# A change to a kernel

A Trainium2 kernel in raw Bass for eight cores. Each change is traced through the code before it is run; then its result is given, and at the end why.

## The inputs

The reference program's inputs, by name, type and shape, before any split over the cores:

~~~text
L0_attn_hidden_states: float32 [1, 2048, 128]
L0_attn_Wq: float32 [128, 128]
L0_attn_bq: float32 [128]
L0_attn_Wk: float32 [128, 128]
L0_attn_bk: float32 [128]
L0_attn_Wv: float32 [128, 128]
L0_attn_bv: float32 [128]
L0_attn_Wo: float32 [128, 128]
L0_attn_bo: float32 [128]
L0_attn_rel_W: float32 [3, 256]
L0_attn_rel_b: float32 [3]
L0_attn_logical_bias: float32 [16, 3]
L0_attn_gate_W: float32 [16, 128]
L0_attn_gate_b: float32 [16]
L0_ffn_Wr1: float32 [128, 64]
L0_ffn_br1: float32 [64]
L0_ffn_ln_scale: float32 [64]
L0_ffn_ln_bias: float32 [64]
L0_ffn_Wr2: float32 [64, 8]
L0_ffn_br2: float32 [8]
L0_ffn_W1: float32 [8, 128, 1024]
L0_ffn_b1: float32 [8, 1024]
L0_ffn_W2: float32 [8, 512, 128]
L0_ffn_b2: float32 [8, 128]
~~~

## The kernel

This version passes the check below. Parts that the changes do not touch are left out, as marked.

~~~python
from contextlib import ExitStack
from dataclasses import dataclass
import concourse.bass as bass
from concourse import mybir
F32 = mybir.dt.float32
F16 = mybir.dt.float16
I32 = mybir.dt.int32
ALU = mybir.AluOpType
ACT = mybir.ActivationFunctionType
AX_X = mybir.AxisListType.X
P = 128
NCORES = 8
S, D = 2048, 128
H, HD = 16, 8
# ... lines 15 to 17 left out
NS = 512
FC = S // NS
CT = NS // P
GROUPS, SIDES, GH = 4, 2, 2
SIDE = P // SIDES
PIECE = GH * HD
LOW_QUERIES, SHIFT_ROW, LOW_KEYS = PIECE, 2 * PIECE, 3 * PIECE
SHIFT_ROWS = 2 * GH
SHIFT_UNIT = 32.0
UQ = P // GH
UNITS = OWN // UQ
# ... lines 29 to 35 left out
HALVES = 2
# ... lines 37 to 39 left out
VG, VH = 4, 2
VP = H // VH
VW = VH * HD + 1
# ... lines 43 to 50 left out
FIRST = [("ident", P), ("wkC", D), ("bkC", 1), ("wqS", GROUPS * P),
         ("bqS", GROUPS), ("qmask", 1), ("zmask", GH), ("relI", 3), ("relJ", 3), ("gateT", 2 * H), ("relb", 3),
         ("gateb", H), ("gateb2", HPS), ("bias", 3 * BH)]
LATER = [("wvT", D), ("woT", GH * D), ("bv", VP * HD), ("bo", D), ("diag", IB), ("wr1", R1), ("br1", R1), ("lns", R1), ("lnb", R1),
         ("wr2", E), ("br2", E), ("b2", D), ("before", E * E), ("b1", E * 2 * FT)]
AT, n = {}, 0
for _name, _w in FIRST + LATER:
    AT[_name] = slice(n, n + _w)
# ... lines 59 to 62 left out
def build(nc, x, consts, w1, w2, out):
# ... lines 64 to 66 left out
    with ctx:
        def sb(name, shape, dt, c=ctx):
            return c.enter_context(nc.sbuf_tensor(name, shape, dt))
        def sem(name, c=ctx):
            return c.enter_context(nc.semaphore(name))
        psS = ctx.enter_context(nc.psum_tensor("psS", [P, 2, 2 * NS], F32))
        psO = ctx.enter_context(nc.psum_tensor("psO", [P, NS], F32))
        psM = ctx.enter_context(nc.psum_tensor("psM", [P, 2, NS], F32))
        psX = ctx.enter_context(nc.psum_tensor("psX", [P, NS], F32))
        banks = [psS[:, 0, 0:NS], psS[:, 0, NS:], psS[:, 1, 0:NS], psS[:, 1, NS:],
                 psO[:, :], psM[:, 0, :], psM[:, 1, :], psX[:, :]]
# ... lines 78 to 108 left out
def variance_and_bits(nc, dve, done, eps, g, t):
    variance_with_eps(nc, done, eps, g, slice(t, t + 1))
# ... lines 111 to 137 left out
def layer(nc, sb, sem, g):
    C, xs, banks, cst = g["C"], g["xs"], g["banks"], g["cst"]
    psS, psO, psM, psX = g["psS"], g["psO"], g["psM"], g["psX"]
    stats, mv, rstd, offset = g["stats"], g["mv"], g["rstd"], g["offset"]
    p_dram, a_dram, w1, w2, out = g["p_dram"], g["a_dram"], g["w1"], g["w2"], g["out"]
    with ExitStack() as ctx:
# ... lines 144 to 147 left out
        V = sb("V", [P, T, H // VH, VW], F32, ctx)
# ... lines 149 to 151 left out
        zm = sb("zm", [P, GH], F16, ctx)
        qum = sb("qum", [P, GROUPS, OWN], F16, ctx)
        qud = sb("qud", [P, GROUPS, OWN], F16, ctx)
        qb = sb("qb", [P, UNITS, GROUPS, GH, UQ], F16, ctx)
# ... lines 156 to 182 left out
        osb = sb("osb", [P, VH * P], F32, ctx)
        den = sb("den", [P, VH, VG], F32, ctx)
        att = sb("att", [P, VP, HD], F32, ctx)
        attT = sb("attT", [VP * HD, GH, P], F32, ctx)
# ... lines 187 to 209 left out
        names = ["first", "later", "bn", "rs", "xn", "xn_act", "tr", "xt", "kc", "kh", "kl", "units", "w_small", "w_q",
# ... lines 211 to 213 left out
                 "exps", "av", "osb", "o_ps", "den", "att", "attb", "aT_ps", "aT", "y_ps", "bo", "y", "st",
# ... lines 215 to 220 left out
        for half in range(HALVES):
            s[f"k_in{half}"] = sem(f"a_k_in{half}", ctx)
            for w in range(P // UQ):
                for v in range(SIDES):
                    s[f"st_in{half}{w}{v}"] = sem(f"a_st_in{half}{w}{v}", ctx)
                    if half:
                        s[f"st_late{half}{w}{v}"] = sem(f"a_st_late{half}{w}{v}", ctx)
        for w in range(P // UQ):
# ... lines 229 to 233 left out
        UB = UQ // IB // SIDES
        ST_INS = 16 * 2
        QSCALE = float(HD) ** -0.5
# ... lines 237 to 248 left out
        def cols(c):
            return slice(c * NS, (c + 1) * NS)
        def unit(n):
            return divmod(n, P // UQ)
        def relation_sums(t, c):
            half, at = divmod(c, FC // HALVES)
            return prob[:, t, half, :, at * NS:(at + 1) * NS]
# ... lines 256 to 259 left out
        WHOLE = slice(0, CW)
        QUARTERS = (slice(0, NS), slice(NS, CW))
        def place(t, c, cols=None):
            return 2 * (0 if (t, c) == (0, 0) else 3 + c if t == 1 else 1 + QUARTERS.index(cols))
        max_banks = (psM[:, 0, :], psM[:, 1, :], psX[:, :])
# ... lines 265 to 268 left out
        with nc.Block() as block:
            @block.sync
            def _(sp):
# ... lines 272 to 275 left out
                def stack_keys(half):
                    sp.wait_ge(s["kl"], 2 * (half + 1))
                    here = slice(half * CW, (half + 1) * CW)
                    for first, part in ((0, kh), (LOW_QUERIES, kh), (LOW_KEYS, kl)):
                        for v in range(SIDES):
                            sp.dma_start(kst[v * SIDE + first:v * SIDE + first + PIECE, :, here],
                                         part[v * SIDE:(v + 1) * SIDE, here]).then_inc(s[f"k_in{half}"], 16)
                def stack_probabilities(t, c, cols=WHOLE, landed="st_in"):
# ... lines 284 to 286 left out
                    if (t, c) == (0, 1):
                        for half in range(HALVES):
                            sp.wait_ge(s[f"k_in{half}"], K_INS)
# ... lines 290 to 294 left out
                    for w in range(P // UQ):
                        mine = slice(w * UQ, (w + 1) * UQ)
                        sp.dma_start(p_dram[k, mine, :, cols], pp[mine, k % 2, :, cols]).then_inc(s[f"p_out{w}"], 16)
                    for w in range(P // UQ):
                        mine = slice(w * UQ, (w + 1) * UQ)
# ... lines 300 to 311 left out
                    for v in range(SIDES):
                        sp.wait_ge(s[f"{landed}{c}{P // UQ - 1}{v}"], ST_INS * (t + 1))
# ... lines 314 to 327 left out
                def load_w1(e):
# ... lines 329 to 337 left out
                    for half in range(2):
                        if half:
                            sp.wait_ge(s[f"w1_in{e % 2}"], 16 * (2 * (e // 2) + 1))
                        here = slice(half * F, (half + 1) * F)
# ... lines 342 to 358 left out
            def _(pool):
# ... lines 360 to 365 left out
                nc.gpsimd.tensor_tensor(wnat[:, 0:2], C("relI")[:, 0:2], C("relI")[:, 2:3].to_broadcast([P, 2]),
                                        ALU.subtract).then_inc(s["w_nat"], 1)
                nc.gpsimd.tensor_copy(wnat[:, 2:], C("gateT")).then_inc(s["w_nat"], 1)
                nc.gpsimd.tensor_tensor(drb[:, :], C("relb")[:, 0:2], C("relb")[:, 2:3].to_broadcast([P, 2]),
                                        ALU.subtract).then_inc(s["w_nat"], 1)
                J = C("relJ")
                nc.gpsimd.tensor_tensor(dJ[:, 0:2], J[:, 0:2], J[:, 2:3].to_broadcast([P, 2]), ALU.subtract).then_inc(s["w_small"], 1)
                nc.gpsimd.tensor_tensor(dJ[:, 2:3], J[:, 1:2], J[:, 0:1], ALU.subtract).then_inc(s["w_small"], 1)
                L = C("bias").rearrange("p (r h) -> p r h", h=BH)
                nc.gpsimd.tensor_tensor(dL[:, 0:2, :], L[:, 0:2, :], L[:, 2:3, :].to_broadcast([P, 2, BH]),
# ... lines 376 to 386 left out
                nc.gpsimd.memset(V[:, :, :, VW - 1:VW], 1.0).then_inc(s["v_ones"], 1)
# ... lines 388 to 390 left out
                def diagonal(n):
                    t, w = unit(n)
                    blocks = slice(n * UB, (n + 1) * UB)
                    rows = slice(w * UB * H, (w + 1) * UB * H)
                    nc.gpsimd.tensor_tensor(
                        acur[:, t, rows, :],
                        ast[:, blocks, :].rearrange("p b (h a) -> p (b h) a", a=1).to_broadcast([P, UB * H, IB]),
                        diag[:, :].rearrange("p (a i) -> p a i", a=1).to_broadcast([P, UB * H, IB]),
# ... lines 399 to 412 left out
                def highs(t, c):
                    for w in range(P // UQ):
# ... lines 415 to 418 left out
                def queries(n):
                    full = [P, GROUPS, GH, UQ]
                    mine = qud[:, :, n * UQ:(n + 1) * UQ]
                    nc.gpsimd.tensor_tensor(qb[:, n], mine.rearrange("p g (a i) -> p g a i", a=1).to_broadcast(full),
                                            zm[:, :].rearrange("p (a z b) -> p a z b", a=1, b=1).to_broadcast(full),
# ... lines 424 to 428 left out
                for r in range(2):
                    nc.gpsimd.tensor_tensor(gated[:, :, r, :], gate, dL[:, r:r + 1, 0:H].to_broadcast([P, QT, H]),
                                            ALU.mult).then_inc(s["gate"], 1)
                nc.gpsimd.tensor_tensor(gtop[:, :, :], gate2, dL[:, 2:3, H:].to_broadcast([P, UNITS, HPS]),
                                        ALU.mult).then_inc(s["gate"], 1)
                pool.wait_ge(s["gate"], 3)
                for t in range(QT):
                    twice = gated[:, t, :, :].rearrange("p r (a h) -> p r a h", a=1).to_broadcast([P, 2, 2, H])
                    nc.gpsimd.tensor_copy(gparts[:, 0, t], twice).then_inc(s["gparts"], 1)
                for t in range(QT):
                    twice = gated[:, t, :, :].rearrange("p r (a h) -> p r a h", a=1).to_broadcast([P, 2, 2, H])
# ... lines 440 to 459 left out
                nc.gpsimd.tensor_tensor(xs[:, 0:QT, :], xs[:, 0:QT, :],
                                        C("bo").rearrange("p (a d) -> p a d", a=1).to_broadcast([P, QT, D]),
# ... lines 462 to 486 left out
            def _(act):
                act.dma_start(cst[:, 0:N_FIRST], g["consts"][:, 0:N_FIRST]).then_inc(s["first"], 16)
                act.preload_act_table_set("natural_log_exp_and_others")
                def root(c):
                    rough_root(nc, act, s["rs"], g, slice(CT * c, CT * (c + 1)), ROOT_STEPS * c)
                def normalize(c):
                    act.wait_ge(s["rs"], ROOT_STEPS * (c + 1))
                    for t in range(CT * c + ON_DVE, CT * (c + 1)):
                        nc.scalar.activation(xn[:, t, :], xs[:, t, :], ACT.Identity, bias=offset[:, t:t + 1],
                                             scale=rstd[:, t:t + 1]).then_inc(s["xn_act"], 1)
# ... lines 497 to 529 left out
                def probabilities(t, c, cols=WHOLE):
                    for step in (logarithm, probability, highs):
                        for r in range(2):
                            step(t, c, r, cols)
                def values(c):
                    act.wait_ge(s["v_ps"], c + 1)
                    nc.scalar.copy(V[:, CT * c:CT * (c + 1), :, 0:VW - 1],
                                   banks[VALUES[c % 2]].rearrange("p (t g n) -> p t g n", t=CT, g=H // VH)).then_inc(s["v"], 1)
                root(0)
                normalize(0)
                root(1)
                tokens(0)
                normalize(1)
# ... lines 543 to 545 left out
                normalize(2)
                root(3)
                normalize(3)
# ... lines 549 to 570 left out
                def top_columns(n):
# ... lines 572 to 574 left out
                    for z in range(GH):
                        half = slice(z * UQ, (z + 1) * UQ)
                        nc.scalar.activation(
                            shpad[half, :, :].rearrange("p g (v r) -> p g v r", v=SIDES)[:, :, :, SHIFT_ROW + GH + z],
                            gtop[half, n, :].rearrange("p (g v) -> p g v", v=SIDES), ACT.Copy,
                            scale=-1.0).then_inc(s["sh_top"], 1)
                def shift_rows(n):
# ... lines 582 to 584 left out
                    nc.scalar.activation(qb[row:row + SHIFT_ROWS, n].rearrange("p g z i -> p (g z i)"),
                                         psX[row:row + SHIFT_ROWS, :], ACT.Copy,
# ... lines 587 to 598 left out
                def copy_outputs(n):
# ... lines 600 to 602 left out
                    nc.scalar.copy(osb[:, :], psO[:, 0:VH * P]).then_inc(s["osb"], 1)
                def copy_transposed(n):
                    t, w = unit(n)
                    act.wait_ge(s["aT_ps"], n + 1)
                    if n >= 2 and w == 0:
                        act.wait_ge(s["y_ps"], t)
                    nc.scalar.copy(attT[:, :, w * UQ:(w + 1) * UQ],
                                   psX[0:VP * HD, 2 * P:3 * P].rearrange("p (z i) -> p z i", z=GH)).then_inc(s["aT"], 1)
                def copy_tokens(t):
                    act.wait_ge(s["xt2_ps"], t + 1)
                    nc.scalar.copy(xT2[:, t, :], banks[ROUTE[t]][:, 0:P]).then_inc(s["xt2"], 1)
                    act.wait_ge(s["xt2"], t + 1)
                    nc.scalar.copy(xp[:, 0, t, :], xT2[:, t, :]).then_inc(s["x_hi"], 1)
                def column_root(roots):
                    rough_root(nc, act, s[roots], g, slice(0, 1))
                def router_gelu(t):
                    if t == 0:
                        act.wait_ge(s["h0"], 9)
                        nc.scalar.activation(hu[:, :], hu[:, :], ACT.Exp, scale=-2.0 * GELU_SCALE).then_inc(s["gelu_exp"], 1)
                    else:
                        act.wait_ge(s["h1"], 6)
                        nc.scalar.activation(hg[:, 1, :], hr[:, 1, :], ACT.Gelu_apprx_tanh).then_inc(s["hg1"], 1)
                def copy_hidden(t):
                    act.wait_ge(s["hT_ps"], t + 1)
                    nc.scalar.copy(hT[:, t, :], banks[ROUTE[t]][0:R1, 2 * P:3 * P]).then_inc(s["hT"], 1)
                def sigmoid(t):
                    act.wait_ge(s[f"r{t}"], 10)
                    f, scale = ((ACT.Exp, -1.0), (ACT.Tanh, 0.5))[t]
                    nc.scalar.activation(apart[:, t, :], apart[:, t, :], f, scale=scale).then_inc(s["sig"], 1)
                def gelu(n):
                    t, e, ft, _ = hidden(n)
                    act.wait_ge(s["x2ps"], n + 1)
                    if n == 0:
                        act.wait_ge(s["b1_sc"], 2)
                    if n >= PACE:
                        act.wait_ge(s["hd"], n - PACE + 1)
                    nc.scalar.activation(G[:, n % PACE, :], banks[X2_BANKS[n % PACE]][:, 0:P], ACT.Gelu_apprx_tanh,
                                         bias=b1s[:, e, FT + ft:FT + ft + 1], scale=1.0 / WSCALE).then_inc(s["gl"], 1)
                shift_rows(0)
                top_columns(1)
                pieces = [(step, 1, c, r) for c in range(HALVES) for step in (logarithm, probability) for r in range(2)]
                beside = dict(zip((2, 4, 6, 8, 10, 12, 14, 17), pieces))
                beside.update({ROUTE_AT["copy_tokens"]: (copy_tokens, 0), ROUTE_AT["router_gelu"]: (router_gelu, 0),
                               ROUTE_AT["copy_hidden"]: (copy_hidden, 0), ROUTE_AT["sigmoid"]: (sigmoid, 0),
                               ROUTE_AT["token_statistics"] + 1: (column_root, "rs0"),
                               ROUTE_AT["router_statistics"] + 1: (column_root, "hrs0")})
                for k in range(STEPS):
                    n, j = divmod(k, T)
                    exps(k)
                    if n > 0 and j == 0:
# ... lines 653 to 665 stand in the diff
                          LAST_AT["router_gelu"]: router_gelu, LAST_AT["copy_hidden"]: copy_hidden,
                          LAST_AT["sigmoid"]: sigmoid}
                for n in range(HIDDEN):
                    gelu(n)
                    if n in beside:
                        beside[n](UNITS - 1 if n == LAST_AT["copy_transposed"] else QT - 1)
            @block.vector
            def _(dve):
                def statistics(c):
                    dve.wait_ge(s[f"x{c}"], 16)
                    tiles = range(CT * c, CT * (c + 1))
                    for t in tiles:
                        nc.vector.bn_stats(stats[:, t, :], xs[:, t, :]).then_inc(s["bn"], 1)
                    for i, t in enumerate(tiles):
                        dve.wait_ge(s["bn"], 2 * CT * c + i + 1)
                        nc.vector.bn_aggr(mv[:, t, :], stats[:, t, :]).then_inc(s["bn"], 1)
                    if c > 0:
                        dve.wait_ge(s["rs"], ROOT_STEPS * (c - 1) + 1)
                    dve.wait_ge(s["bn"], 2 * CT * (c + 1))
                    return slice(CT * c, CT * (c + 1))
                def normalize(c):
                    tiles = slice(CT * c, CT * (c + 1))
                    dve.wait_ge(s["rs"], ROOT_STEPS * c + 6)
                    nc.vector.scalar_tensor_tensor(offset[:, tiles], mv[:, tiles, 0], -1.0, rstd[:, tiles], ALU.mult,
                                                   ALU.mult).then_inc(s["rs"], 1)
                    for t in range(CT * c, CT * c + ON_DVE):
                        nc.vector.tensor_scalar(xn[:, t, :], xs[:, t, :], mv[:, t, 0:1], rstd[:, t:t + 1],
                                                ALU.subtract, ALU.mult).then_inc(s["xn"], 1)
                def root(c):
                    newton_root(nc, dve, s["rs"], g, slice(CT * c, CT * (c + 1)), ROOT_STEPS * c)
                def low_keys(c):
                    dve.wait_ge(s["kh"], c + 1)
                    nc.vector.scalar_tensor_tensor(kl[:, cols(c)], banks[KEYS[c]], C("bkC"), kh[:, cols(c)], ALU.add,
                                                   ALU.subtract).then_inc(s["kl"], 1)
                tiles = statistics(0)
                variance_with_eps(nc, s["rs"], LN_EPS, g, tiles)
                for c in range(FC):
                    if c + 1 < FC:
                        tiles = statistics(c + 1)
                    if c == 3:
                        low_keys(0)
                    root(c)
                    normalize(c)
                    if c + 1 < FC:
                        variance_with_eps(nc, s["rs"], LN_EPS, g, tiles)
                low_keys(1)
                dve.wait_ge(s["w_small"], 4)
                nc.vector.scalar_tensor_tensor(dL[:, 2, :], dL[:, 0, :], 0.0, dL[:, 1, :], ALU.max, ALU.max).then_inc(s["w_top"], 1)
# ... lines 714 to 716 left out
                nc.vector.tensor_tensor(alpha[:, :, :], nat[:, :, 0:2],
                                        drb[:, :].rearrange("p (a n) -> p a n", a=1).to_broadcast([P, QT, 2]),
                                        ALU.add).then_inc(s["nat"], 1)
                nc.vector.tensor_tensor(gate, nat[:, :, 2:],
                                        C("gateb").rearrange("p (a n) -> p a n", a=1).to_broadcast([P, QT, H]),
                                        ALU.add).then_inc(s["nat"], 1)
                nat2 = banks[NATURAL][:, P:P + UNITS * HPS].rearrange("p (n h) -> p n h", n=UNITS)
                nc.vector.tensor_tensor(gate2, nat2,
                                        C("gateb2").rearrange("p (a n) -> p a n", a=1).to_broadcast([P, UNITS, HPS]),
                                        ALU.add).then_inc(s["nat"], 1)
                dve.wait_ge(s["nat"], 1)
                nc.vector.tensor_scalar(turn[:, :, 0:2], alpha[:, :, :], -1.0, None, ALU.mult).then_inc(s["turn"], 1)
                nc.vector.tensor_tensor(turn[:, :, 2], alpha[:, :, 1], alpha[:, :, 0], ALU.subtract).then_inc(s["turn"], 1)
                nc.vector.tensor_tensor(turn[:, :, 3], alpha[:, :, 0], alpha[:, :, 1], ALU.subtract).then_inc(s["turn"], 1)
                for gr in range(GROUPS):
                    dve.wait_ge(s["qum"], gr // 2 * 2 + 2)
                    nc.vector.scalar_tensor_tensor(qud[:, gr, :], banks[OWN_QUERIES[gr // 2]][:, gr % 2 * OWN:(gr % 2 + 1) * OWN],
                                                   bqs[:, gr:gr + 1], qum[:, gr, :], ALU.add,
                                                   ALU.subtract).then_inc(s["qud"], 1)
                def sums(c):
                    dve.wait_ge(s["ex"], EXPS * c + 4)
                    a = relation_sums(0, c)
                    nc.vector.tensor_tensor(a, a, ex[:, 0, c % 2, :, :], ALU.add).then_inc(s["add0"], 1)
                    dve.wait_ge(s["add0"], c + 1)
                    nc.vector.tensor_scalar(a, a, CAP, None, ALU.min).then_inc(s["sum0"], 1)
                def cap(c):
                    dve.wait_ge(s["add_last"], c - FC // HALVES + 1)
                    a = relation_sums(0, c)
                    nc.vector.tensor_scalar(a, a, CAP, None, ALU.min).then_inc(s["sum0"], 1)
                def maxima(lo, hi):
                    for m in range(lo, min(hi, MAXS)):
                        dve.wait_ge(s["mxs"], m + 1)
                        nc.vector.reduce_max(mx[:, m:m + 1], psM[:, m % 2, :], AX_X).then_inc(s["mxused"], 1)
                def maximum(job):
                    if job.first:
                        dve.wait_ge(s["sh"], GH * job.unit)
                    dve.wait_ge(s["mxs"], job.done)
                    nc.vector.reduce_max(mx[:, job.m:job.m + 1], max_banks[job.bank], AX_X).then_inc(s["mxused"], 1)
                def shift(n):
                    dve.wait_ge(s["mxused"], MAXS * (n + 1))
                    dve.wait_ge(s["zero_sh"], 1)
                    if n > 0:
                        dve.wait_ge(s["sh_ps"], n)
                    for z in range(GH):
                        half = slice(z * UQ, (z + 1) * UQ)
                        nc.vector.tensor_reduce(
                            shpad[half, :, :].rearrange("p g (v r) -> p g v r", v=SIDES)[:, :, :, SHIFT_ROW + z],
                            mx[half, :].rearrange("p (c g v) -> p g v c", c=FC, v=SIDES), AX_X, ALU.max,
                            negate=True).then_inc(s["sh"], 1)
                def shift_rows(n):
                    dve.wait_ge(s["sh_ps"], n + 1)
                    dve.wait_ge(s["qb"], n + 1)
# ... lines 769 to 790 stand in the diff
                    nc.vector.tensor_tensor(xs[:, t, :], xs[:, t, :], psX[:, 3 * P:], ALU.add).then_inc(s["y"], 1)
                    dve.wait_ge(s["y"], t + 1)
                    nc.vector.bn_stats(stats[:, t, :], xs[:, t, :]).then_inc(s["st"], 1)
                def token_statistics(t):
                    dve.wait_ge(s["st"], t + 1)
                    nc.vector.bn_aggr(mv[:, t, :], stats[:, t, :]).then_inc(s[f"ag{t}"], 1)
                    dve.wait_ge(s[f"ag{t}"], 1)
                    if t == 0:
                        variance_with_eps(nc, s["rs0"], LN_EPS, g, slice(0, 1))
                    else:
                        variance_and_bits(nc, dve, s[f"rs{t}"], LN_EPS, g, t)
                def token_root(t):
                    guess_root(nc, dve, s[f"rs{t}"], g, t)
                def normalize_tokens(t):
                    dve.wait_ge(s[f"rs{t}"], ROOTED_STEPS[t])
                    nc.vector.tensor_scalar(xn2[:, t, :], xs[:, t, :], mv[:, t, 0:1], rstd[:, t:t + 1],
                                            ALU.subtract, ALU.mult).then_inc(s["xn2"], 1)
                def low_tokens(t):
                    dve.wait_ge(s["x_hi"], t + 1)
                    nc.vector.tensor_tensor(xp[:, 1, t, :], xT2[:, t, :], xp[:, 0, t, :], ALU.subtract).then_inc(s["x_lo"], 1)
                def router_statistics(t):
                    dve.wait_ge(s["h_ps"], t + 1)
                    done = s[f"h{t}"]
                    nc.vector.tensor_tensor(hr[:, t, :], banks[ROUTE[t]][:, P:P + R1], C("br1"), ALU.add).then_inc(done, 1)
                    dve.wait_ge(done, 1)
                    nc.vector.bn_stats(stats[:, t, :], hr[:, t, :]).then_inc(done, 1)
                    dve.wait_ge(done, 2)
                    dve.wait_ge(s["xn2"], t + 1)
                    nc.vector.bn_aggr(mv[:, t, :], stats[:, t, :]).then_inc(done, 1)
                def router_variance(t):
                    dve.wait_ge(s[f"h{t}"], 3)
                    if t == 0:
                        variance_with_eps(nc, s["hrs0"], ROUTER_EPS, g, slice(0, 1))
                    else:
                        variance_and_bits(nc, dve, s[f"hrs{t}"], ROUTER_EPS, g, t)
                def router_root(t):
                    guess_root(nc, dve, s[f"hrs{t}"], g, t)
                def normalize_router(t):
                    done, h = s[f"h{t}"], hr[:, t, :]
                    dve.wait_ge(s[f"hrs{t}"], ROOTED_STEPS[t])
                    nc.vector.tensor_scalar(h, h, mv[:, t, 0:1], rstd[:, t:t + 1], ALU.subtract, ALU.mult).then_inc(done, 1)
                    dve.wait_ge(done, 4)
                    nc.vector.tensor_tensor(h, h, C("lns"), ALU.mult).then_inc(done, 1)
                    dve.wait_ge(done, 5)
                    nc.vector.tensor_tensor(h, h, C("lnb"), ALU.add).then_inc(done, 1)
                def before_gelu():
                    done, h = s["h0"], hr[:, 0, :]
# ... lines 838 to 843 left out
                def after_gelu():
# ... lines 845 to 848 left out
                    nc.vector.reciprocal(hu[:, :], hu[:, :]).then_inc(done, 1)
                    dve.wait_ge(done, 11)
                    nc.vector.tensor_tensor(hg[:, 0, :], hr[:, 0, :], hu[:, :], ALU.mult).then_inc(s["hg0"], 1)
                def rank(t):
# ... lines 853 to 858 left out
                    mine = l.rearrange("p (e a) -> p e a", a=1).to_broadcast([P, E, E])
                    other = l.rearrange("p (a e) -> p a e", a=1).to_broadcast([P, E, E])
# ... lines 861 to 866 left out
                    nc.vector.tensor_tensor(flat(same), flat(same), C("before"), ALU.mult).then_inc(done, 1)
# ... lines 868 to 877 left out
                def compare(t):
# ... lines 879 to 882 left out
                    nc.vector.scalar_tensor_tensor(apart[:, t, :], l, 2.0, row[:, t:t + 1].to_broadcast([P, E]), ALU.mult,
                                                   ALU.subtract).then_inc(done, 1)
                def weigh(t):
                    done, a = s[f"r{t}"], apart[:, t, :]
                    dve.wait_ge(s["sig"], t + 1)
                    if t == 0:
                        nc.vector.tensor_scalar(a, a, 1.0, CAP, ALU.add, ALU.min).then_inc(done, 1)
                        dve.wait_ge(done, 11)
                        nc.vector.reciprocal(a, a).then_inc(done, 1)
# ... lines 892 to 898 left out
                    dve.wait_ge(s["wT_ps"], t + 1)
                    nc.vector.tensor_copy(wtT[:, t, :], banks[ROUTE[t]][0:E, 0:P]).then_inc(s["wT"], 1)
                def add_b2(t):
                    dve.wait_ge(s["b2_ps"], t + 1)
                    if t > 0:
                        dve.wait_ge(s["acc"], B2_BEFORE)
                    nc.vector.tensor_tensor(xs[:, t, :], xs[:, t, :], banks[ROUTE[t]][:, 2 * P:3 * P], ALU.add).then_inc(s["b2_in"], 1)
                def gated_hidden(n):
                    t, e, ft, to = hidden(n)
                    dve.wait_ge(s["x1ps"], n + 1)
                    dve.wait_ge(s["gl"], n + 1)
                    if ft == 0 and to >= 2:
                        dve.wait_ge(s["yps"], to - 1)
                    nc.vector.scalar_tensor_tensor(hid[:, to % 2, ft, :], banks[X1_BANKS[n % PACE]][:, 0:P],
                                                   b1s[:, e, ft:ft + 1], G[:, n % PACE, :], ALU.add,
                                                   ALU.mult).then_inc(s["hd"], 1)
                def gather(to):
                    t, e = divmod(to, E)
                    dve.wait_ge(s["yps"], to + 1)
                    if e == 0:
                        dve.wait_ge(s["wd"], t + 1)
                    if to in (0, B2_BEFORE):
                        dve.wait_ge(s["b2_in"], t + 1)
                    else:
                        dve.wait_ge(s["acc"], to)
                    nc.vector.scalar_tensor_tensor(xs[:, t, :], banks[SUM_BANK][:, 0:P], down_wts[:, t, e:e + 1], xs[:, t, :],
                                                   ALU.mult, ALU.add).then_inc(s["acc"], 1)
                sums(0)
                low_keys(2)
                low_keys(3)
                maxima(0, 2)
                sums(1)
                maxima(2, CAP_AT[0])
                cap(2)
                maxima(CAP_AT[0], CAP_AT[1])
                cap(3)
                maxima(CAP_AT[1], MAXS)
                shift(0)
                shift_rows(0)
                dve.wait_ge(s["v"], FC)
                nc.vector.memset(psO[:, :], 0.0).then_inc(s["zero_o"], 1)
                for k in range(STEPS):
                    n, j = divmod(k, T)
                    if n + 1 < UNITS and j == SHIFT_AT:
                        shift(n + 1)
                    for job in MAXIMA_AT[k]:
                        maximum(job)
# ... lines 946 to 952 stand in the diff
                        token_statistics(0)
                    if k == ROUTE_AT["token_root"]:
                        improve_column(nc, dve, s["rs0"], g, 0)
                    if k == ROUTE_AT["normalize_tokens"]:
                        normalize_tokens(0)
                    if k == ROUTE_AT["low_tokens"]:
                        low_tokens(0)
                    if k == ROUTE_AT["router_statistics"]:
                        router_statistics(0)
                        router_variance(0)
                    if k == ROUTE_AT["normalize_router"]:
                        improve_column(nc, dve, s["hrs0"], g, 0)
                        normalize_router(0)
                        before_gelu()
                    if k == ROUTE_AT["after_gelu"]:
                        after_gelu()
                    if k == ROUTE_AT["rank"]:
                        rank(0)
                        count(0)
                        choose(0)
                        compare(0)
                    if k == ROUTE_AT["weigh"]:
                        weigh(0)
                copy_weights(0)
                add_b2(0)
                last = QT - 1
                beside = {LAST_AT["residual"]: residual, LAST_AT["token_statistics"]: token_statistics,
                          LAST_AT["token_root"]: token_root, LAST_AT["normalize_tokens"]: normalize_tokens,
                          LAST_AT["low_tokens"]: low_tokens, LAST_AT["router_statistics"]: router_statistics,
                          LAST_AT["router_variance"]: router_variance, LAST_AT["router_root"]: router_root,
                          LAST_AT["normalize_router"]: normalize_router, LAST_AT["rank"]: rank, LAST_AT["count"]: count,
                          LAST_AT["choose"]: choose, LAST_AT["compare"]: compare, LAST_AT["weigh"]: weigh,
                          LAST_AT["copy_weights"]: copy_weights, LAST_AT["add_b2"]: add_b2}
                for n in range(HIDDEN):
                    t, e, ft, to = hidden(n)
                    gated_hidden(n)
                    if n == LAST_AT["normalize"]:
                        normalize(UNITS - 1)
                    if n in beside:
                        beside[n](last)
                    if ft == FT - 2 and to > 0:
                        gather(to - 1)
                gather(QT * E - 1)
            @block.tensor
            def _(pe):
                pe.wait_ge(s["first"], 16)
                def tokens(c):
# ... lines 1000 to 1012 left out
                def natural():
# ... lines 1014 to 1017 left out
                    for n in range(UNITS):
                        for z in range(GH):
                            ins = nc.tensor.matmul(banks[NATURAL][z * UQ:(z + 1) * UQ, P + n * HPS:P + (n + 1) * HPS],
                                                   xT[:, n * UQ:(n + 1) * UQ],
# ... lines 1022 to 1047 left out
                def max_product(n, m, out):
                    c, gr, v = max_of(m)
                    side = slice(v * SIDE, (v + 1) * SIDE)
# ... lines 1051 to 1067 left out
                def shift_transpose(n):
# ... lines 1069 to 1071 left out
                    pe.wait_ge(s["sh"], GH * (n + 1))
                    pe.wait_ge(s["sh_top"], GH * (n + 1))
                    for gr in range(GROUPS):
                        ins = nc.tensor.transpose(psX[:, gr * P:(gr + 1) * P], shpad[:, gr, :], C("ident"))
# ... lines 1076 to 1078 left out
                def bias(k, block, v, own):
# ... lines 1080 to 1083 left out
                    side, b, at = slice(rows * SIDE, rows * SIDE + ROWS), w * UB + block, (SIDES * block + rows) * IB
# ... lines 1085 to 1116 left out
                def product(k, gr, v):
                    n, j = divmod(k, T)
                    side = slice(v * SIDE, (v + 1) * SIDE)
# ... lines 1120 to 1149 left out
                def times_v(k):
# ... lines 1151 to 1154 left out
                    for a in range(VP // VG):
                        for r in range(VG):
                            at = a * VG + r
                            ins = nc.tensor.matmul(psO[32 * r:32 * r + VW, a * P:(a + 1) * P], V[:, j, at, :],
# ... lines 1159 to 1161 left out
                def outputs(n):
# ... lines 1163 to 1165 left out
                    for a in range(VP // VG):
                        ins = nc.tensor.transpose(psX[:, a * P:(a + 1) * P], osb[:, a * P:(a + 1) * P], C("ident"))
                    ins.then_inc(s["o_ps"], 1)
                def out_transpose(n):
                    pe.wait_ge(s["attb"], n + 1)
                    nc.tensor.transpose(psX[0:VP * HD, 2 * P:3 * P], att[:, :, :].rearrange("p h d -> p (h d)"),
                                        C("ident")).then_inc(s["aT_ps"], 1)
                def out_project(t):
                    pe.wait_ge(s["aT"], 2 * (t + 1))
                    wo = C("woT").rearrange("p (z d) -> p z d", z=GH)
                    for z in range(GH):
                        ins = nc.tensor.matmul(psX[:, 3 * P:], attT[:, z, :], wo[0:VP * HD, z, :], start=z == 0, stop=z == GH - 1)
# ... lines 1178 to 1200 left out
                def up(n):
# ... lines 1202 to 1210 left out
                    for half, done, used, bank in ((1, "x2ps", "gl", X2_BANKS[n % PACE]), (0, "x1ps", "hd", X1_BANKS[n % PACE])):
                        if n >= PACE:
                            pe.wait_ge(s[used], n - PACE + 1)
                        here = slice(half * F + ft * P, half * F + (ft + 1) * P)
# ... lines 1215 to 1282 left out
                beside = {ROUTE_AT["transpose_tokens"]: transpose_tokens, ROUTE_AT["router_hidden"]: router_hidden,
                          ROUTE_AT["transpose_hidden"]: transpose_hidden, ROUTE_AT["router_logits"]: router_logits}
                for k in range(STEPS):
# ... lines 1286 to 1293 left out
                            own_biases(k)
                        products(k)
                        if k == 0:
                            other_biases(0)
                        for job in jobs[:SIDES]:
                            maximum(job)
                        jobs = jobs[SIDES:]
                    if k == 2:
                        pe.wait_ge(s["zero_o"], 1)
                    if k > 1:
                        times_v(k - 2)
                    for job in jobs:
                        maximum(job)
                    if n > 0 and j == OUTPUTS_AT:
                        outputs(n - 1)
                    if n > 0 and j == OUT_TRANSPOSE_AT:
                        out_transpose(n - 1)
                    if n > 0 and n % 2 == 0 and j == PROJECT_AT:
                        out_project(n // 2 - 1)
                    if n + 1 < UNITS and j == SHIFT_AT:
                        shift_transpose(n + 1)
                    if k in beside:
                        beside[k](0)
                other_biases(STEPS - 1)
                times_v(STEPS - 2)
                up(0)
                times_v(STEPS - 1)
                transpose_weights(0)
                up(1)
                weighted_b2(0)
                outputs(UNITS - 1)
                beside = {LAST_AT["out_transpose"]: out_transpose, LAST_AT["out_project"]: out_project,
                          LAST_AT["transpose_tokens"]: transpose_tokens, LAST_AT["router_hidden"]: router_hidden,
                          LAST_AT["transpose_hidden"]: transpose_hidden, LAST_AT["router_logits"]: router_logits,
                          LAST_AT["transpose_weights"]: transpose_weights, LAST_AT["weighted_b2"]: weighted_b2}
                for n in range(2, HIDDEN):
                    t, e, ft, to = hidden(n)
                    up(n)
                    if to > 0:
                        for part in DOWN_AT[ft]:
                            down(to - 1, part)
                    if n in beside:
                        beside[n](UNITS - 1 if n == LAST_AT["out_transpose"] else QT - 1)
                for part in range(FT):
                    down(QT * E - 1, part)
def x_view(x):
    return x.rearrange("(t p) d -> p t d", p=P)
# ... lines 1341 to 1347 stand in the diff
@dataclass
class Maximum:
    unit: int
    m: int
    bank: int
    first: bool
    free: int
    done: int
def maxima_jobs():
    at, done, used = [[] for _ in range(STEPS)], MAXS, [MAXS - 1, MAXS, 0]
    for n in range(1, UNITS):
        begin = 0 if n == 1 else T * (n - 2) + SHIFT_AT
        lone = LONE_AT if n == 1 else ()
        pairs = PAIRS - len(lone) // SIDES
        for p in range(pairs):
            k = begin + p
            places = [(SIDES * p + v, v) for v in (1, 0)]
            if k in lone:
                places.append((SIDES * pairs + lone.index(k), THIRD))
            for m, bank in places:
                done += 1
                at[k].append(Maximum(n, m, bank, not at[k] and p == 0, used[bank], done))
# ... lines 1370 to 1376 stand in the diff
LAST_AT = {"normalize": 1, "out_transpose": 4, "copy_transposed": 4, "out_project": 5, "residual": 5, "token_statistics": 6,
           "token_root": 7, "normalize_tokens": 13, "transpose_tokens": 15, "copy_tokens": 15, "low_tokens": 16,
           "router_hidden": 17, "router_statistics": 17, "router_variance": 18, "router_root": 19, "normalize_router": 25,
           "router_gelu": 27, "transpose_hidden": 29, "copy_hidden": 29, "router_logits": 31, "rank": 31, "count": 32,
           "choose": 33, "compare": 34, "sigmoid": 36, "weigh": 37, "transpose_weights": 40, "copy_weights": 40,
           "weighted_b2": 43, "add_b2": 43}
CAP_AT = (18, 26)
WARM = (1, 3, 4, 0)
B2_BEFORE = (LAST_AT["add_b2"] - 2) // FT
DOWN_AT = ((), (0, 1), (2, 3), ())
_NAMES = ["attn_Wq", "attn_bq", "attn_Wk", "attn_bk", "attn_Wv", "attn_bv", "attn_Wo", "attn_bo", "attn_rel_W",
          "attn_rel_b", "attn_logical_bias", "attn_gate_W", "attn_gate_b", "ffn_Wr1", "ffn_br1", "ffn_ln_scale",
          "ffn_ln_bias", "ffn_Wr2", "ffn_br2", "ffn_b1", "ffn_b2"]
def kernel(**inputs):
    import numpy as np
    import concourse.bacc as bacc
    from concourse.bass_utils import run_bass_kernel_spmd
    g = {n: np.asarray(inputs["L0_" + n]) for n in _NAMES}
    packed = np.zeros((P, N_CONST), np.float32)
    def put(name, a):
        packed[:, AT[name]] = a
    put("wvT", g["attn_Wv"].T)
    def by_tile(a):
        return a.reshape(SIDES, GROUPS, GH, HD, -1)
    put("wkC", by_tile(g["attn_Wk"]).transpose(0, 2, 3, 1, 4).reshape(D, D).T)
    put("bkC", by_tile(g["attn_bk"]).transpose(0, 2, 3, 1, 4).reshape(D, 1))
    wo = g["attn_Wo"].T.reshape(VP, GH, HD, D).transpose(0, 2, 1, 3)
    packed[:VP * HD, AT["woT"]] = wo.reshape(VP * HD, GH * D)
    def by_side(a):
        return a.reshape(SIDES, GROUPS, GH, -1).transpose(2, 1, 0, 3)
    gate_w = by_side(g["attn_gate_W"]).reshape(H, D)
    put("gateT", np.concatenate([g["attn_gate_W"], gate_w]).T)
    put("relI", g["attn_rel_W"][:, :D].T)
    put("relJ", g["attn_rel_W"][:, D:].T)
    wq = by_tile(g["attn_Wq"]).reshape(SIDES, GROUPS, PIECE, D).transpose(1, 0, 2, 3)
    bq = by_tile(g["attn_bq"]).reshape(SIDES, GROUPS, PIECE, 1).transpose(1, 0, 2, 3)
    wq_rows = np.zeros((GROUPS, SIDES, 4, PIECE, D), np.float32)
    bq_rows = np.zeros((GROUPS, SIDES, 4, PIECE, 1), np.float32)
    for piece in (0, 1, 3):
        wq_rows[:, :, piece] = wq
        bq_rows[:, :, piece] = bq
    put("wqS", wq_rows.reshape(GROUPS * P, D).T)
    put("bqS", bq_rows.reshape(GROUPS, P).T)
    low = np.zeros((SIDES, 4, PIECE), np.float32)
    low[:, 1] = 1
    put("qmask", low.reshape(P, 1))
    put("zmask", np.tile(np.repeat(np.eye(GH, dtype=np.float32), HD, axis=0), (P // PIECE, 1)))
    put("gateb2", np.repeat(by_side(g["attn_gate_b"]).reshape(GH, HPS), UQ, axis=0))
    bias = g["attn_logical_bias"]
    sides = np.repeat(by_side(bias).reshape(GH, HPS, 3).transpose(0, 2, 1), UQ, axis=0)
    put("bias", np.concatenate([np.broadcast_to(bias.T, (P, 3, H)), sides], 2).reshape(P, -1))
    bv = g["attn_bv"].reshape(VP, GH, HD).transpose(1, 0, 2)
    put("bv", np.repeat(bv.reshape(GH, VP * HD), UQ, axis=0))
# ... lines 1430 to 1453 left out
~~~

## The check

Each version is built for the chip and then run in the instruction-level simulator with its race detector on. The run must end, and the outputs must be finite and agree with the reference within bounds. A version can fail by a data race, a semaphore race, a deadlock, NaN or inf, wrong values, a read of memory that it has not written, or a refusal by the build. The simulator fills memory that was never written with NaN and refuses most reads of bytes that still belong to an earlier tile.

## Change 1, to the kernel above

~~~diff
--- before.py
+++ after.py
@@ -653,13 +653,13 @@
                         copy_outputs(n - 1)
                     if n > 0 and j == OUT_TRANSPOSE_AT - 1:
                         copy_transposed(n - 1)
-                    if k in beside:
-                        step, *which = beside[k]
-                        step(*which)
                     if j == SHIFT_AT and n + 1 < UNITS:
                         shift_rows(n + 1)
                         if n + 2 < UNITS:
                             top_columns(n + 2)
+                    if k in beside:
+                        step, *which = beside[k]
+                        step(*which)
                 act.preload_act_table_set("gelu_apprx_tanh_and_others")
                 copy_outputs(UNITS - 1)
                 beside = {LAST_AT["copy_transposed"]: copy_transposed, LAST_AT["copy_tokens"]: copy_tokens,
@@ -769,22 +769,29 @@
                     nc.vector.tensor_scalar(qb[SHIFT_ROW:SHIFT_ROW + SHIFT_ROWS, n].rearrange("p g z i -> p (g z i)"),
                                             psX[SHIFT_ROW:SHIFT_ROW + SHIFT_ROWS, :], 1.0 / SHIFT_UNIT, None,
                                             ALU.mult).then_inc(s["shrow"], 1)
-                def normalize(n):
+                def output_sums(n):
                     dve.wait_ge(s["o_ps"], n + 1)
                     if n > 0:
                         dve.wait_ge(s["aT_ps"], n)
+                    sums_of = psX[:, 0:VH * P].rearrange("p (a r w) -> p a r w", a=VP // VG, r=VG)[:, :, :, VW - 1]
+                    nc.vector.reciprocal(den[:, :, :], sums_of).then_inc(s["den"], 1)
+                def divide(n, z):
+                    dve.wait_ge(s["den"], n + 1)
                     v = psX[:, 0:VH * P].rearrange("p (a r w) -> p a r w", a=VP // VG, r=VG)
-                    nc.vector.reciprocal(den[:, :, :], v[:, :, :, VW - 1]).then_inc(s["den"], 1)
-                    dve.wait_ge(s["den"], n + 1)
-                    for z in range(GH):
-                        half = slice(z * UQ, (z + 1) * UQ)
-                        nc.vector.tensor_tensor(att[half, :, :].rearrange("p (a r) d -> p a r d", a=VP // VG),
-                                                v[half, :, :, z * HD:(z + 1) * HD],
-                                                den[half, :, :].rearrange("p a (r b) -> p a r b", b=1)
-                                                .to_broadcast([UQ, VP // VG, VG, HD]), ALU.mult).then_inc(s["att"], 1)
+                    half = slice(z * UQ, (z + 1) * UQ)
+                    nc.vector.tensor_tensor(att[half, :, :].rearrange("p (a r) d -> p a r d", a=VP // VG),
+                                            v[half, :, :, z * HD:(z + 1) * HD],
+                                            den[half, :, :].rearrange("p a (r b) -> p a r b", b=1)
+                                            .to_broadcast([UQ, VP // VG, VG, HD]), ALU.mult).then_inc(s["att"], 1)
+                def add_bv(n):
                     dve.wait_ge(s["att"], GH * (n + 1))
                     a = att[:, :, :].rearrange("p h d -> p (h d)")
                     nc.vector.tensor_tensor(a, a, C("bv"), ALU.add).then_inc(s["attb"], 1)
+                def normalize(n):
+                    output_sums(n)
+                    for z in range(GH):
+                        divide(n, z)
+                    add_bv(n)
                 def residual(t):
                     dve.wait_ge(s["y_ps"], t + 1)
                     dve.wait_ge(s["bo"], 1)
@@ -946,7 +953,11 @@
                     if n + 1 < UNITS and j == SHIFT_AT:
                         shift_rows(n + 1)
                     if n > 0 and j == OUTPUTS_AT:
-                        normalize(n - 1)
+                        output_sums(n - 1)
+                    if n > 0 and OUTPUTS_AT < j <= OUTPUTS_AT + GH:
+                        divide(n - 1, j - OUTPUTS_AT - 1)
+                    if n > 0 and j == OUTPUTS_AT + GH + 1:
+                        add_bv(n - 1)
                     if n > 0 and n % 2 == 0 and j == PROJECT_AT:
                         residual(n // 2 - 1)
                     if k == ROUTE_AT["token_statistics"]:
@@ -1341,7 +1352,7 @@
 def max_of(m):
     c, rest = divmod(m, SIDES * GROUPS)
     return c, rest // SIDES, rest % SIDES
-OUTPUTS_AT, OUT_TRANSPOSE_AT, PROJECT_AT = 2, 4, 6
+OUTPUTS_AT, OUT_TRANSPOSE_AT, PROJECT_AT = 2, 6, 8
 SHIFT_AT = 14
 LONE_AT = (3, 6, 9, 12)
 THIRD = 2
@@ -1370,7 +1381,7 @@
                 used[bank] = done
     return at
 MAXIMA_AT = maxima_jobs()
-ROUTE_AT = {"token_statistics": 39, "token_root": 41, "normalize_tokens": 46, "transpose_tokens": 49, "copy_tokens": 49,
+ROUTE_AT = {"token_statistics": 41, "token_root": 43, "normalize_tokens": 46, "transpose_tokens": 49, "copy_tokens": 49,
             "low_tokens": 50, "router_hidden": 51, "router_statistics": 51, "normalize_router": 53, "router_gelu": 57,
             "after_gelu": 57, "transpose_hidden": 60, "copy_hidden": 60, "router_logits": 61, "rank": 61, "sigmoid": 63,
             "weigh": 63}
~~~

### Trace

1. Hunks in order.
 - ACT loop: the `beside[k]` step moves below `shift_rows(n + 1)` and `top_columns(n + 2)`. Touches ACT issue order at k with j == 14.
 - DVE helpers: `normalize` is split into `output_sums` (waits `o_ps`, `aT_ps`; psX to `den`), `divide(n, z)` (waits `den`; psX and `den` to half of `att`), and `add_bv` (waits `att`, increments `attb`). `normalize` calls all of them.
 - DVE loop: the parts run at j = 2, 3 and 4, 5.
 - Constants: `OUT_TRANSPOSE_AT` 4 to 6, `PROJECT_AT` 6 to 8.
 - `ROUTE_AT`: `token_statistics` 39 to 41, `token_root` 41 to 43.

2. Sizes. T = 2048/128 = 16. `OWN` is in a left-out line; 2048/8 = 256 rows fits QT = 2 and the `ROUTE_AT` keys up to 63, so UNITS = 4 and STEPS = 64. MAXS = 4·2·4 = 32.

3. ACT reorder. `beside` keys are 2, 4, ..., 14, 17, 42, 49, 52, 57, 60, 63. Those with j == 14 are only k = 14 (30, 46 and 62 are absent). There `probability(1, 1, 0)` now follows `shift_rows(1)` and `top_columns(2)`. Does `shift_rows(1)` need anything that only this piece releases? It needs `sh_ps`, from PE `shift_transpose(1)`, which waits for `sh` from DVE `shift(1)` at k = 14. That needs `mxused` 64. Unit 1 uses 14 pairs at k = 0..13 plus 4 lone jobs at 3, 6, 9, 12, which makes 32, so DVE has them all. It also needs `qb` from Pool `queries(1)`. Could Pool sit in `highs(1, 1)` first? The last `probability` piece, c = 1, r = 1, runs at k = 17, after ACT's `shift_rows(1)` in both orders. A Pool order that put both relations before `queries(1)` would already block the passing kernel. A wait for r = 0 alone before `queries(1)` would lie in the left-out lines 399 to 459; nothing printed shows one.

4. Other users of the delayed piece: it concerns t = 1, whose probabilities serve units 2 and 3 (k from 32). The order of pieces among themselves stays, so counts on their semaphores stay. `shpad` and `qb` are not touched by the printed piece arguments. No printed cycle appears.

5. `den` by hand. Unit 0: at k = 18 `output_sums(0)` waits `o_ps` 1, and the reciprocal brings `den` to 1. At k = 19 `divide(0, 0)` waits `den` 1; at k = 20 `divide(0, 1)` does too, giving `att` 2. At k = 21 `add_bv(0)` waits `GH * 1` = 2 and gives `attb` 1. Unit 2: k = 50 to 53, `den` 3, `att` 6, `attb` 3. Unit 3: `normalize(3)` in the tail gives `den` 4, `att` 8, `attb` 4. Every part runs once per unit; j reaches 5 in every trip, so none is skipped.

6. Overwriting `att` and `den`. `divide` lost its own `aT_ps` wait; is `att` still read by the earlier transpose? `dve.wait_ge(s["aT_ps"], n)` stands in `output_sums`, earlier on the same queue, so it holds the later divides as well. That transpose waited for `attb` n, which itself followed `att` 2n, so the earlier divides had finished reading `den`. Both overwrites are closed by that line. In the reciprocal's operand, `sums_of` is the same psX view and column 16 as before.

7. psX stays live longer: k = 16n+2 to 16n+4. Who may write that bank meanwhile? The Trainium skill's PSUM page makes any two engines in one bank and quadrant collide even at other columns. PE writers:
 - `out_transpose`, now at j = 6, opens with `pe.wait_ge(s["attb"], n + 1)`, after both divides.
 - `out_project` waits for `aT`, later still.
 - `shift_transpose` at j = 14 waits for `sh`, incremented by DVE after the divides in its strict queue.
 - `maximum` with bank `THIRD` exists only at k = 3, 6, 9, 12, before any output.
 ACT readers: `copy_transposed` waits for `aT_ps`; its `shift_rows` waits for `sh_ps`.

8. One more possible user: `banks[ROUTE[0]]`, and `ROUTE` is left out. PE `router_hidden` at k = 51 now has `divide(2, 0)` and `divide(2, 1)` at DVE k = 51 and 52 beside it, while `low_tokens` at 50 comes before them. Were `ROUTE[0]` psX, an `x_lo` wait would no longer cover the divides. Printed evidence points elsewhere: unit 3's maxima take k = 30 to 45, which leaves psM free before `transpose_tokens` at 49, and in the tail `weighted_b2(0)` is followed at once by PE `outputs(3)` while DVE runs `add_b2(0)` from the route bank. This stays unproved, a residual risk.

9. Deadlock over the moved transpose. ACT at k = 16n+5 runs `exps(k)`, then `copy_transposed(n - 1)` waits for `aT_ps`. PE issues that transpose at 16n+6 after `products` and `times_v(16n+4)`. ACT has already finished exps up to 16n+5. The distance of one step is the same as 3 to 4 before, so double-buffered psS suffices. PE waits for `attb`, from DVE at 16n+5, whose maxima come from PE steps no later than 16n+5. For n = 3: DVE at 51 needs `h_ps` from PE 51, ACT at 52 needs `hrs0` from DVE 51, and at 53 `add_bv(2)` precedes `normalize_router`, which uses ACT's root from 52. PE 54 then proceeds, and ACT leaves its wait at 53. No cycle.

10. Projection. `out_project(0)` is at k = 40 and waits for `aT` 4: `copy_transposed(0)` at 21 and `(1)` at 37. DVE `residual(0)` at 40 follows. `copy_transposed(2)` at 53 waits for `y_ps` 1 before it rewrites `attT`; PE produced it at 40. The `residual` read of psX ends before `shift_transpose(3)` at 46, since DVE `shift(3)` comes after it and PE waits for its `sh`. The ACT read of psX at k = 21 against `shift_transpose(2)` at 30 rests on waits in lines 1069 to 1071, or on the PE dependencies there; the waits are unaltered by the later step and the order of issue is the same.

11. Statistics. `residual(0)` at 40 precedes `token_statistics(0)` at 41, which waits for `st` 1. ACT `column_root` follows the constant to 42 and consumes `rs0` from DVE 41. DVE `improve_column` at 43 waits inside the helper for the root, and `normalize_tokens` at 46 waits for `ROOTED_STEPS[0]`. Had `token_statistics` stayed at 39 it would have blocked on `st`; the move removes that. Key 42 overwrites no other key in `beside`.

12. Operands. `divide` takes one PSUM tensor (`v`) and one SBUF tensor (`den`), writes SBUF, and both inputs start at partition 0 or 64 together. This is the same instruction form, legal for VectorE. No new memory is allocated.

13. Weighing. No fault is met in the printed lines. The riskiest new access is the DVE read of psX in `divide` up to j = 4, closed for the transpose by `pe.wait_ge(s["attb"], n + 1)`. What remains open is the unseen `ROUTE[0]` bank, which would give a data race, and Pool's unseen order. The forecast is a pass.

Verdict before the run: it passes the check (chance of passing: 85 in 100).

### Result

The version passed the check. It also gave the right result on a Trainium2 chip.

## Why change 1 passed

A near version deadlocked:

~~~text
DeadlockException: Deadlock detected!
simulate(): machine quiescent with 58 timeline(s) still parked — deadlock:
  core 0 I-1519: parked on SemWait { wait: SyncWait { sync_type: semaphore, id: 167, ant_name: Some("a_st"), wait_mode: sem_ge_imm, wait_value: Some(1), wait_reg: None }, receive_overhead_ns: 7 }
  core 0 I-236: parked on SemWait { wait: SyncWait { sync_type: semaphore, id: 196, ant_name: Some("a_acc"), wait_mode: sem_ge_imm, wait_value: Some(8), wait_reg: None }, receive_overhead_ns: 0 }
[cut]
~~~

From that version to this one:

~~~diff
--- before.py
+++ after.py
@@ -1382,5 +1382,5 @@
     return at
 MAXIMA_AT = maxima_jobs()
-ROUTE_AT = {"token_statistics": 39, "token_root": 41, "normalize_tokens": 46, "transpose_tokens": 49, "copy_tokens": 49,
+ROUTE_AT = {"token_statistics": 41, "token_root": 43, "normalize_tokens": 46, "transpose_tokens": 49, "copy_tokens": 49,
             "low_tokens": 50, "router_hidden": 51, "router_statistics": 51, "normalize_router": 53, "router_gelu": 57,
             "after_gelu": 57, "transpose_hidden": 60, "copy_hidden": 60, "router_logits": 61, "rank": 61, "sigmoid": 63,
~~~

The place most easily broken is the DVE queue's own order. `residual(n // 2 - 1)` first runs at n = 2 and `j == PROJECT_AT`. With `PROJECT_AT` at 8 that is k = 32 + 8 = 40; with 6 it was k = 38. `residual(0)` holds the `bn_stats` that raises `st` to 1, and `token_statistics(0)` opens with `dve.wait_ge(s["st"], t + 1)`. Both sit on the one DVE stream, so the call must come after the residual in issue order. Inside one trip the code already places `residual` before `token_statistics`, so the constant must be at least 40. `"token_statistics": 41` keeps 40 before 41.

The near version differs only in the old 39 and 41. There DVE waits at k = 39 for an increment that its own code issues at k = 40. The message fits: I-1519 is parked on `a_st` with wait value 1. I-236, on `a_acc` at 8, and the other parked timelines are likely downstream; the message does not name their engines. In the kernel before the change, 38 before 39 protected the wait.

The new `token_root` at 43 keeps ACT's `column_root` (41 + 1 = 42) ahead of `improve_column`. The rule, that a wait placed before its only increment on the same engine's stream never ends, comes from the code and the message. The near version on a chip: not run.

The trace in hindsight. Step 11 decided it: it puts `residual(0)` at 40 before `token_statistics(0)` at 41 and says that 39 "would have blocked on `st`", which the near version's run confirms. Step 13 nevertheless named psX in `divide` as the riskiest access.

Step 10 is false in one number: "at k = 40 and waits for `aT` 4". The code has `2 * (t + 1)` with t = 0, so the wait is for 2, met by the copies at k = 21 and 37.

Step 8 rested on the unprinted `ROUTE`, step 3 on unprinted Pool order, and step 10 partly on unprinted waits in `shift_transpose`. The pass settles, for the checker, that none of these breaks this version.

To carry over. When a constant moves a step to a later trip of an unrolled loop, list every step on the same engine that waits for its increment, here `st`, and compare the trip numbers, including those held in a separate schedule table.
